# A change to a kernel

A Trainium2 kernel in raw Bass. Each change is traced through the code before it is run; then its result is given, and at the end why.

## The inputs

From the reference program:

~~~python
kernel_name = 'mk_xattn_ffn_d2_seqx_r8_d462a8'
~~~

The reference program's inputs, by name, type and shape:

~~~text
x: float32 [16, 128, 128]
ctx_1024: float32 [16, 128, 128]
L0_xattn_WQ: float32 [128, 128]
L0_xattn_WK: float32 [128, 128]
L0_xattn_WV: float32 [128, 128]
L0_xattn_WO: float32 [128, 128]
L0_xattn_bO: float32 [128]
L0_ffn_rw1: float32 [128, 128]
L0_ffn_rb1: float32 [128]
L0_ffn_rw2: float32 [128, 8]
L0_ffn_rb2: float32 [8]
L0_ffn_ew1: float32 [8, 128, 256]
L0_ffn_eb1: float32 [8, 256]
L0_ffn_ew2: float32 [8, 256, 128]
L0_ffn_eb2: float32 [8, 128]
L1_xattn_Wq: float32 [128, 128]
L1_xattn_bq: float32 [128]
L1_xattn_Wk: float32 [128, 128]
L1_xattn_bk: float32 [128]
L1_xattn_Wv: float32 [128, 128]
L1_xattn_bv: float32 [128]
L1_xattn_Wo: float32 [128, 128]
L1_xattn_bo: float32 [128]
L1_ffn_sim_matrix: float32 [128, 16]
L1_ffn_gates: float32 [16]
L1_ffn_q_proj: float32 [16, 128, 128]
L1_ffn_k_proj: float32 [16, 128, 128]
L1_ffn_v_proj: float32 [16, 128, 128]
L1_ffn_o_proj: float32 [16, 128, 128]
~~~

## The kernel

This version passes the check below. Parts that the changes do not touch are left out, as marked.

~~~python
import concourse.bass as bass
from concourse import mybir
from contextlib import ExitStack
import numpy as np
F32, F32R, BF16 = mybir.dt.float32, mybir.dt.float32r, mybir.dt.bfloat16
ALU = mybir.AluOpType
ACT = mybir.ActivationFunctionType
AX = mybir.AxisListType
B, S, D = 16, 128, 128
H, HD = 16, 8
KD = 4
QUADS, PER = 4, 4
SLOTS = 32
NEGMAX = 24
E0, H0 = 8, 256
HC = H0 // 128
E1 = 16
G, GT = 4, 4
GW = GT * S
EPS = 1e-5
TINY = 1e-24
SCALE = HD ** -0.5
SCALE1 = D ** -0.5
def r2(ap):
    return ap.bitcast(F32)
class Core:
    def __init__(self, nc, ctx):
        self.nc, self.ctx, self.phases = nc, ctx, 0
        self.bank = [ctx.enter_context(nc.psum_tensor(f"bank{i}", [128, 512], F32)) for i in range(8)]
        self.rooms, self.ew_place, self.proj_place = ExitStack(), ExitStack(), ExitStack()
        self.x = self.sb("x_res", [128, B, D])
    def sb(self, name, shape, dt=F32):
        return self.ctx.enter_context(self.nc.sbuf_tensor(name, shape, dt))
    def room(self):
        self.rooms.close()
        return lambda *what: self.at(self.rooms, *what)
    def at(self, stack, name, shape, dt=F32):
        return stack.enter_context(self.nc.sbuf_tensor(f"{name}_{self.phases}", shape, dt))
    def sem(self, name):
        one = self.nc.alloc_semaphore(name=name)
        self.sems.append(one)
        return one
    def phase(self, build, a):
        self.sems = []
        self.phases += 1
        PASSED.append(self.sem(f"passed{self.phases}"))
        build(self.nc, self, a)
        self.nc.clear_and_free_semaphores(self.sems)
        self.nc.all_engine_barrier()
def chain(eng, sem):
    count = [0]
    def link(ins):
        count[0] += 1
        ins.then_inc(sem, 1)
        eng.wait_ge(sem, count[0])
    return link
PASSED = []
def stand(eng, sem, value):
    eng.wait_ge(sem, value)
    eng.sem_inc(PASSED[-1], 1)
def setup(nc, k, a):
    sb, sem = k.sb, k.sem
# ... lines 63 to 70 left out
    k.wrows = nc.dram_tensor("wrows", (G, E1, GW), F32).ap()
# ... lines 72 to 116 left out
    k.weights_in = [nc.alloc_semaphore(name=f"weights_in{n}") for n in range(2)]
# ... lines 118 to 126 left out
        def _(sp):
            for dst, src in loads:
                sp.dma_start(dst, src).then_inc(s_load, 16)
            sp.wait_ge(s_load, 16 * len(loads))
        @block.gpsimd
        def _(pool):
            pool.memset(k.ones[:], 1.0).then_inc(s_pool, 1)
            pool.memset(k.mhalf[:], -0.5).then_inc(s_pool, 1)
            pool.wait_ge(s_pool, 2)
        @block.vector
        def _(dve):
            dve.wait_ge(s_load, 16 * len(loads))
            dve.tensor_copy(k.identr[:], k.ident[:]).then_inc(s_c, 1)
            dve.tensor_copy(k.identb[:], k.ident[:]).then_inc(s_c, 1)
            dve.tensor_copy(k.mask_qk[:], k.mask1[:].unsqueeze(1).broadcast_to([128, PER, S])).then_inc(s_c, 1)
            dve.wait_ge(s_c, 3)
ZEROED = 10
def zero_pads(pool, k, done):
    for n in range(2):
        pool.memset(r2(k.kpad[n][:]), 0.0).then_inc(done, 1)
        pool.memset(r2(k.qpad[n][:]), 0.0).then_inc(done, 1)
        pool.memset(k.vaug[n][:], 0.0).then_inc(done, 1)
    pool.wait_ge(done, 6)
    for n in range(2):
        pool.memset(r2(k.kpad[n][:, :, NEGMAX:NEGMAX + 2]), 1.0).then_inc(done, 1)
        pool.memset(k.vaug[n][:, :, HD], 1.0).then_inc(done, 1)
    pool.wait_ge(done, ZEROED)
def attention_room(k):
    sb = k.room()
# ... lines 156 to 161 left out
    k.qraw = sb("qraw", [128, 2, D])
    k.kvraw = sb("kvraw", [128, 2, 2 * D])
    k.pve = sb("pve", [128, 2, QUADS * S])
    k.rt = sb("rope_tmp", [128, 2, 2, D])
    k.kd = [sb(f"kd{n}", [128, QUADS, S], F32R) for n in range(KD)]
    k.q1 = [sb(f"q1{n}", [128, QUADS, S], F32R) for n in range(2)]
    k.q2 = [sb(f"q2{n}", [128, QUADS, S], F32R) for n in range(2)]
    k.pt = [sb(f"pt{n}", [128, PER, S]) for n in range(QUADS)]
    k.negm = sb("negm", [128, 2, H])
    k.rden = sb("rden", [128, 2, H])
def ffn_room(k, n):
    k.rooms.close()
    k.ew_place.close()
    if n:
        k.proj_place.close()
        k.p1l = [k.at(k.proj_place, f"proj_low{m}", [128, E1, 128], F32R) for m in range(3)]
    else:
        k.ew1l = k.at(k.ew_place, "ew1_low", [128, E0, H0], F32R)
        k.ew2l = k.at(k.ew_place, "ew2_low", [128, E0, HC, D], F32R)
    sb = k.room()
    k.tn, k.tT = sb("t", [128, B, D]), sb("tT", [128, B, S])
    k.stat16, k.mv16, k.rstd16 = sb("stat16", [128, B, 6]), sb("mv16", [128, B, 2]), sb("rstd16", [128, B])
    k.wT, k.wpad = (sb(s, w, F32 if n else F32R) for s, w in (("wT", [128, B * S]), ("wpad", [128, B, 128])))
    k.lg, k.ex, k.sel, k.tmp, k.best = (sb(s, [128, B, E1]) for s in ("logits", "ex", "chosen", "tmp", "best"))
    k.top, k.rn = sb("top", [128, 3, B]), sb("rn", [128, 2, B])
    depth = Z1 if n else 4
    k.hw = [sb(f"hw{m}", [128, GW]) for m in range(2)]
    k.zh, k.zl = ([sb(f"{s}{m}", [128, GW], F32R) for m in range(depth)] for s in ("z_high", "z_low"))
    if n:
        k.p1h = [sb(f"proj_high{m}", [128, E1, 128], F32R) for m in range(4)]
        k.p1l.append(sb("proj_low3", [128, E1, 128], F32R))
        k.wb = [sb(f"wb{m}", [128, GW]) for m in range(RING)]
        k.oh, k.ol = sb("o_high", [128, GW], F32R), sb("o_low", [128, GW], F32R)
        k.pT, k.vt, k.probs = (sb(s, [128, GW]) for s in ("probsT", "v_rows", "probs"))
        k.scaled = [sb(f"scaled{m}", [128, OQ, D]) for m in range(2)]
        k.side = sb("side", [128, GT, D])
        k.qkv = [sb(f"qkv{m}", [128, GW]) for m in range(3)]
        k.nm4 = sb("nm4", [128, 3, GT])
        k.wo16 = sb("w_over_den", [128, 2, GT, E1])
    else:
        k.ew1h, k.ew2h = sb("ew1_high", [128, E0, H0], F32R), sb("ew2_high", [128, E0, HC, D], F32R)
        k.th, k.tl = sb("tT_high", [128, B, S], F32R), sb("tT_low", [128, B, S], F32R)
        k.silu = sb("router_silu", [128, G, GW])
        k.hs, k.yT = [sb(f"hs{m}", [128, GW]) for m in range(2)], sb("yT", [128, GW])
def attention(nc, k, a, n):
    rope = n == 1
    attention_room(k)
    ctxT = a["ctxT"]
    IN, TK, TQ, SC, ST, PV = k.bank[0], k.bank[1], k.bank[2], k.bank[3:5], k.bank[5:7], k.bank[7]
    sem = lambda s: k.sem(f"L{n}_{s}")
    (xn_r, kv_r, kvc_r, xt_r, xtc_r, q_r, qc_r, kpad_r, ktr_r, kd_r, qpad_r, qtr_r, q1_r, vaug_r,
     s_r, max_r, slot_r, rez_r, q2tr_r, q2_r, st_r, exp_r, prob_r, pv_r, pvc_r, otr_r, on_r, ot_r, otc_r, op_r,
     res_r, var_r, rstd_r, kspin_r, khi_r, qspin_r, qhi_r, den_r, slot0_r, stat_r, bias_r, bo_r, qbias_r) = map(sem, (
        "xn", "kv", "kv_copied", "xT", "xT_copied", "q", "q_copied", "kpad", "k_turned", "kd",
        "qpad", "q_turned", "q1", "vaug", "scores", "max", "slots", "rezeroed", "q2_turned", "q2",
        "scoresT", "exp", "probs", "pv", "pv_copied", "pv_turned", "o", "oT", "oT_copied", "outproj",
        "residual", "var", "rstd", "k_spun", "k_high", "q_spun", "q_high", "den", "slot0", "stat",
        "k_bias", "x_bias", "q_bias"))
    kexp_r = [sem(f"kexp{m}") for m in range(2)]
    pads_zero = sem("pads_zero")
    kexp_zero, q2exp_zero = ([sem(f"{s}{m}_zero") for m in range(2)] for s in ("kexp", "q2exp"))
    ctx_in = [sem(f"ctx_in{m}") for m in range(2)]
    q2exp_r = [sem(f"q2exp{m}") for m in range(2)]
    if n:
        prob_r = exp_r
    def early(b, by=2):
        return isinstance(b, int) and b < by
    def steps(eng, step):
        for b in range(-1, KD):
            step(b, b % KD)
        with eng.Fori(1, B // KD - 1) as i:
            for m in range(KD):
                step(i * KD + m, m)
        for b in range(B - KD, B + 2):
            step(b, b % KD)
    def isin(b):
        return not isinstance(b, int) or 0 <= b < B
    with nc.Block() as block:
        @block.sync
        def _(sp):
            def load_ctx(b, par):
                if not early(b):
                    stand(sp, kv_r, b - 1)
                sp.dma_start(k.ctxc[:, par, :], ctxT[:, bass.ds(b * S, S)]).then_inc(ctx_in[par], 16)
            def apart(dst, src, done):
                for j in range(PER):
                    rows = slice(SLOTS * j, SLOTS * (j + 1))
                    sp.dma_start(r2(dst[rows, :, j, :]), r2(src[rows, :, :])).then_inc(done, 16)
            def step(b, m):
                par, p, pp = m % 2, b + 1, 1 - m % 2
                if n == 0 and isinstance(b, int):
                    for dst, src, done in k.load_at.get(b, ()):
                        sp.dma_start(dst, src).then_inc(done, 16)
# ... lines 255 to 273 left out
        def _(pool):
            def step(b, m):
# ... lines 276 to 278 left out
                if isin(s):
                    stand(pool, q2tr_r, s + 1)
                    pool.memset(r2(k.qpad[pp][:, :, NEGMAX:NEGMAX + 2]), 0.0).then_inc(rez_r, 1)
                if isin(b):
                    if not early(b):
# ... lines 284 to 292 left out
                if isin(p):
# ... lines 294 to 301 left out
                    split(pool, k.qpad[pp], src, (0, 1), 2, qhi_r, p, qpad_r)
                if isin(s) and n == 0:
                    for q in range(QUADS):
                        stand(pool, exp_r, QUADS * s + q + 1)
                        pool.affine_select(out=k.pt[q][:], in_=k.pt[q][:], compare_op=ALU.is_ge, fill=0.0, base=0,
                                           pattern=[[0, PER], [1, S]], channel_multiplier=-1).then_inc(prob_r, 1)
                if isinstance(b, int) and b == -1:
                    pool.memset(r2(k.q2exp[0][:]), 0.0).then_inc(q2exp_zero[0], 1)
            zero_pads(pool, k, pads_zero)
            rstd(pool, k, 0, 0, var_r, rstd_r)
            steps(pool, step)
        @block.scalar
        def _(act):
            def exps(s, quads):
                for q in quads:
                    act.wait_ge(st_r, QUADS * s + q + 1)
                    if not early(s, 1):
                        act.wait_ge(pv_r, QUADS * (s - 1) + q + 1)
                    act.activation(k.pt[q][:], ST[q % 2][:], ACT.Exp, scale=SCALE).then_inc(exp_r, 1)
            def step(b, m):
                par, p, pp, s, t = m % 2, b + 1, 1 - m % 2, b - 1, b - 2
                if isin(p):
                    act.wait_ge(kv_r, p + 1)
                    act.wait_ge(xt_r, p + 1)
                    if not early(p):
                        act.wait_ge(kpad_r, 2 * (p - 1))
                        act.wait_ge(vaug_r, p - 1)
                    act.activation(k.kvraw[:, pp, :], IN[:, 0:256], ACT.Copy).then_inc(kvc_r, 1)
                    if not early(p):
                        act.wait_ge(q_r, p - 1)
                    act.activation(k.xnT[:, pp, :], IN[:, 384:512], ACT.Copy).then_inc(xtc_r, 1)
                if isin(t):
                    act.wait_ge(pv_r, QUADS * (t + 1))
                    if not early(t):
                        act.wait_ge(otr_r, t - 1)
                    act.activation(k.pve[:, par, :], PV[:], ACT.Copy).then_inc(pvc_r, 1)
                if isin(p):
                    act.wait_ge(q_r, p + 1)
                    if not early(p):
                        act.wait_ge(qpad_r, 2 * (p - 1))
                    act.activation(k.qraw[:, pp, :], IN[:, 256:384], ACT.Copy).then_inc(qc_r, 1)
                    act.wait_ge(ktr_r, p + 1)
                    if not early(p, KD):
                        act.wait_ge(st_r, QUADS * (p - KD + 1))
                        act.wait_ge(kexp_r[pp], 32 * (p - pp))
                    act.activation(k.kd[(m + 1) % KD][:], TK[:], ACT.Copy).then_inc(kd_r, 1)
                if isin(s):
                    exps(s, (0, 1))
                if isin(t):
                    act.wait_ge(ot_r, t + 1)
                    if not early(t):
                        act.wait_ge(op_r, t - 1)
                    act.activation(k.ot[:, par, :], IN[:, 0:128], ACT.Copy).then_inc(otc_r, 1)
                if isin(s):
                    exps(s, (2, 3))
                if isin(b):
                    act.wait_ge(q2tr_r, b + 1)
                    if not early(b):
                        act.wait_ge(q2exp_r[par], 32 * (b - par))
                    act.activation(k.q2[par][:], TK[:], ACT.Copy).then_inc(q2_r, 1)
                if isin(p):
                    act.wait_ge(qtr_r, p + 1)
                    if not early(p):
                        act.wait_ge(s_r, QUADS * (p - 1))
                    act.activation(k.q1[pp][:], TQ[:], ACT.Copy).then_inc(q1_r, 1)
            steps(act, step)
        @block.vector
        def _(dve):
            def maxima(b, par, quads):
                for q in quads:
                    dve.wait_ge(s_r, QUADS * b + q + 1)
                    dve.tensor_reduce(k.negm[:, par, PER * q:PER * q + PER],
                                      SC[q % 2][:].rearrange("p (h s) -> p h s", s=S), AX.X, ALU.max,
                                      negate=True).then_inc(max_r, 1)
            def step(b, m):
# ... lines 377 to 402 left out
                if isin(b):
# ... lines 404 to 408 left out
                    dve.wait_ge(slot0_r, b + 1)
                    dve.tensor_tensor(slot[:, :, 1], k.negm[:, par, :], r2(slot[:, :, 0]), ALU.subtract)\
                       .then_inc(slot_r, 1)
                if isin(p + 1):
                    normed(dve, k, p + 1, par, k.xn[:, par, :], rstd_r, xn_r, xt_r, b + 1)
                if isin(t):
# ... lines 415 to 417 left out
                    dve.tensor_tensor(xt, IN[:, 128:256], xt, ALU.add).then_inc(res_r, 1)
                if isinstance(b, int) and b == -1:
                    dve.memset(r2(k.kexp[1][:]), 0.0).then_inc(kexp_zero[1], 1)
                if isinstance(b, int) and b == 0:
                    dve.memset(r2(k.q2exp[1][:]), 0.0).then_inc(q2exp_zero[1], 1)
            if n:
                dve.wait_ge(k.weights_in[0], 16 * k.weight_loads[0])
            moments(dve, k, 0, 0, stat_r, var_r)
            dve.memset(r2(k.kexp[0][:]), 0.0).then_inc(kexp_zero[0], 1)
            normed(dve, k, 0, 0, k.xn[:, 0, :], rstd_r, xn_r, None, 0)
            steps(dve, step)
# ... lines 429 to 432 left out
                def pass1(quads):
                    for q in quads:
                        if not early(QUADS * b + q):
                            pe.wait_ge(max_r, QUADS * b + q - 1)
                        if n == 0:
                            pe.matmul(SC[q % 2][:], k.identb[:], k.mask_qk[:], start=True, stop=False,
                                      skip_group_check=True)
                        pe.matmul(SC[q % 2][:], k.q1[par][:, q, :], k.kexp[par][:, q, :, :], start=n == 1,
                                  stop=True, skip_group_check=n == 0).then_inc(s_r, 1)
                def pass2(quads):
                    for q in quads:
                        if not early(QUADS * s + q):
                            pe.wait_ge(exp_r, QUADS * s + q - 1)
                        pe.matmul(ST[q % 2][:], k.kd[(m - 1) % KD][:, q, :], k.q2exp[pp][:, q, :, :], start=True,
                                  stop=True).then_inc(st_r, 1)
# ... lines 448 to 516 left out
def turn(pe, bank, pad, identr, done):
    for q in range(QUADS):
        mm = pe.matmul(bank[:, q * S:q * S + S], pad[:, PER * q:PER * q + PER, :], identr[:], start=True, stop=True)
    mm.then_inc(done, 1)
def split(eng, pad, src, hi, lo, first, count, done):
    s3 = src.rearrange("p (h d) -> p h d", d=HD)
    at = lambda n: pad[:, :, n * HD:n * HD + HD]
    slots = pad[:].rearrange("p h (s d) -> p h s d", d=HD)[:, :, hi[0]:hi[1] + 1:hi[1] - hi[0], :]
    eng.tensor_copy(slots, s3.unsqueeze(2).broadcast_to([128, H, 2, HD])).then_inc(first, 1)
    stand(eng, first, count + 1)
    eng.tensor_tensor(at(lo), s3, r2(at(hi[0])), ALU.subtract).then_inc(done, 2)
def spin(eng, k, src, which, sem, count):
    t1, t2 = k.rt[:, which, 0, :], k.rt[:, which, 1, :]
# ... lines 530 to 542 left out
def tile_of(t, b):
    return t[:, b, :] if isinstance(b, int) else t[:, bass.ds(b, 1), :].rearrange("p a d -> p (a d)")
def rstd(pool, k, b, par, var_r, rstd_r):
    stand(pool, var_r, b + 1)
    pool.tensor_scalar(k.rstd[:, par, :], k.mv[:, par, 1:2], EPS, None, ALU.add).then_inc(rstd_r, 1)
    pool.wait_ge(rstd_r, 2 * b + 1)
    pool.tensor_tensor(k.rstd[:, par, :], k.rstd[:, par, :], k.mhalf[:, 0:1], ALU.pow).then_inc(rstd_r, 1)
def moments(dve, k, b, par, stat_r, var_r):
    dve.bn_stats(k.stat[:, par, :], tile_of(k.x, b)).then_inc(stat_r, 1)
    stand(dve, stat_r, b + 1)
    dve.bn_aggr(k.mv[:, par, :], k.stat[:, par, :]).then_inc(var_r, 1)
def normed(dve, k, b, par, out, rstd_r, xn_r, used, used_at):
    dve.wait_ge(rstd_r, 2 * (b + 1))
    if used is not None and not (isinstance(b, int) and b < 2):
        dve.wait_ge(used, used_at)
    dve.tensor_scalar(out, tile_of(k.x, b), k.mv[:, par, 0:1], k.rstd[:, par, :],
                      ALU.subtract, ALU.mult).then_inc(xn_r, 1)
def after(eng, sem, value):
    if not (isinstance(value, int) and value <= 0):
        eng.wait_ge(sem, value)
def halves(k, n):
    return list(zip(k.p1, k.p1h, k.p1l)) if n else [(k.ew1, k.ew1h, k.ew1l), (k.ew2, k.ew2h, k.ew2l)]
def route(nc, k, n):
    ffn_room(k, n)
# ... lines 567 to 572 left out
    E = E1 if n else E0
    TR, HR, LG = k.bank[0:4], (k.bank[4], k.bank[5], k.bank[7]), k.bank[6]
# ... lines 575 to 580 left out
    with nc.Block() as block:
        @block.sync
        def _(sp):
            if n:
                for g in range(G):
                    sp.wait_ge(out_r, g + 1)
                    sp.dma_start(k.wrows[g], k.wT[0:E1, g * GW:(g + 1) * GW]).then_inc(rows_r, 16)
                sp.wait_ge(rows_r, 16 * G)
        @block.gpsimd
        def _(pool):
# ... lines 591 to 598 left out
            if n:
# ... lines 600 to 606 left out
                pool.tensor_tensor(k.sn[:], k.sim[:], k.nrm[:, 1, :], ALU.mult).then_inc(sn_r, 1)
            for i, (whole, high, low) in enumerate(weights):
                pool.wait_ge(high_r, i + 1)
                pool.tensor_tensor(low[:], whole[:], r2(high[:]), ALU.subtract).then_inc(low_r, 1)
            if n == 0:
                for g in range(G):
                    pool.wait_ge(th_r, g + 1)
                    pool.tensor_tensor(group(k.tl, g), group(k.tT, g), r2(group(k.th, g)), ALU.subtract).then_inc(tl_r, 1)
        @block.vector
        def _(dve):
# ... lines 617 to 619 left out
            def stats(g):
                for b in range(g * GT, (g + 1) * GT):
                    dve.bn_stats(k.stat16[:, b, :], k.x[:, b, :]).then_inc(stat_r, 1)
                for b in range(g * GT, (g + 1) * GT):
                    dve.wait_ge(stat_r, b + 1)
                    dve.bn_aggr(k.mv16[:, b, :], k.stat16[:, b, :]).then_inc(mv_r, 1)
            def norm(g):
                dve.wait_ge(mv_r, GT * (g + 1))
                dve.wait_ge(rstd_r, g + 1)
                for b in range(g * GT, (g + 1) * GT):
                    dve.tensor_scalar(k.tn[:, b, :], k.x[:, b, :], k.mv16[:, b, 0:1], k.rstd16[:, b:b + 1],
                                      ALU.subtract, ALU.mult).then_inc(t_r, 1)
            stats(0)
            for g in range(1, G):
                stats(g)
                norm(g - 1)
            norm(G - 1)
            dve.memset(k.wpad[:] if n else r2(k.wpad[:]), 0.0).then_inc(pad_r, 1)
            if n == 0:
                rows = lambda first: k.ident[:, first:first + E].unsqueeze(2).broadcast_to([128, E, 128])
# ... lines 640 to 652 left out
            if n:
                dve.wait_ge(rn_r, 1)
                link(dve.tensor_tensor(lg, raw, wide(k.rn[:, 0, :]), ALU.mult))
                link(dve.tensor_tensor(lg, lg, k.sig[:].unsqueeze(1).broadcast_to([128, B, E]), ALU.subtract))
            else:
                link(dve.tensor_tensor(lg, raw, k.rb2[:].unsqueeze(1).broadcast_to([128, B, E]), ALU.add))
# ... lines 659 to 673 left out
            if n:
# ... lines 675 to 680 left out
                top = k.rn[:, 1, :]
            dve.tensor_tensor(ex, lg, wide(top), ALU.subtract).then_inc(for_exp, 1)
            dve.wait_ge(exped, 1)
            link(dve.tensor_tensor(ex, ex, sel, ALU.mult))
# ... lines 685 to 690 left out
            else:
                link(dve.tensor_copy(k.wpad[:, :, 0:E], ex))
                dve.tensor_tensor(k.wpad[:, :, E:2 * E], ex, r2(k.wpad[:, :, 0:E]), ALU.subtract).then_inc(wpad_r, 1)
        @block.scalar
        def _(act):
            act.wait_ge(k.weights_in[n], 16 * k.weight_loads[n])
            for whole, high, _ in weights:
                act.activation(high[:], whole[:], ACT.Copy).then_inc(high_r, 1)
            if n:
                act.wait_ge(sq_r, 1)
                act.activation(k.sig[:], k.gates[:], ACT.Exp, scale=-1.0).then_inc(gate_r, 1)
            for g in range(G):
                act.wait_ge(tt_r, GT * (g + 1))
                act.activation(flat(group(k.tT, g)), TR[g][:], ACT.Copy).then_inc(ttc_r, 1)
            if n == 0:
                for g in range(G):
                    act.wait_ge(hr_r, g + 1)
                    act.activation(k.silu[:, g, :], HR[g % 3][:], ACT.Silu, bias=k.rb1[:]).then_inc(hrc_r, 1)
                for g in range(G):
                    act.activation(flat(group(k.th, g)), TR[g][:], ACT.Copy).then_inc(th_r, 1)
            act.wait_ge(for_exp, 1)
            act.activation(ex, ex, ACT.Exp).then_inc(exped, 1)
            for g in range(G):
                act.wait_ge(turned, g + 1)
                act.activation(k.wT[:, g * GW:(g + 1) * GW], TR[g][:], ACT.Copy).then_inc(out_r, 1)
        @block.tensor
        def _(pe):
            def logits(g):
                for t in range(GT):
                    b = g * GT + t
                    rows = k.silu[:, g, t * S:(t + 1) * S] if n == 0 else k.tT[:, b, :]
                    pe.wait_ge(hrc_r if n == 0 else ttc_r, g + 1)
                    if n:
                        pe.wait_ge(sn_r, 1)
                    pe.matmul(LG[:, b * E:(b + 1) * E], rows, k.sn[:] if n else k.rw2[:], start=True, stop=True)\
                      .then_inc(lg_r, 1)
            if n:
                pe.wait_ge(sq_r, 1)
                pe.matmul(LG[:, 0:E1], k.ones[:], k.sq[:], start=True, stop=True).then_inc(n2_r, 1)
            for g in range(G):
                for t in range(GT):
                    b = g * GT + t
                    pe.wait_ge(t_r, b + 1)
                    pe.transpose(TR[g][:, t * S:t * S + S], k.tn[:, b, :], k.ident[:]).then_inc(tt_r, 1)
            for g in range(G + 1):
                if n == 0 and g < G:
                    pe.wait_ge(ttc_r, g + 1)
                    after(pe, hrc_r, g - 2)
                    pe.matmul(HR[g % 3][:], k.rw1[:], flat(group(k.tT, g)), start=True, stop=True).then_inc(hr_r, 1)
                if g > 1:
                    logits(g - 2)
            logits(G - 1)
            pe.wait_ge(wpad_r, 1)
            if n == 0:
                pe.wait_ge(th_r, G)
            for g in range(G):
                for t in range(GT):
                    at = TR[g][:, t * S:t * S + S]
                    if n:
                        mm = pe.transpose(at, k.wpad[:, g * GT + t, :], k.ident[:])
                    else:
                        mm = pe.matmul(at, k.wpad[:, g * GT + t, :], k.identr[:], start=True, stop=True)
                mm.then_inc(turned, 1)
RING, Z1, AHEAD, OQ = 8, 6, 3, 4
ATTEND_AT = (1, 4, 8)
UNITS_AT = {e: ((1, e - 9),) for e in range(9, E1)} | {E1: ((1, 7), (1, 8))} | {e: ((2, e + 9),) for e in range(0, 7)}
LATE = tuple(UNITS_AT[e][0] for e in range(0, 7))
UNITS = GT * E1 // OQ
BY_ACT = (1, 3, 5, 9, 11, 13)
BY_DVE = tuple(u for u in range(UNITS) if u not in BY_ACT)
def three(pe, out, w, x, first, last):
    (wh, wl), (xh, xl) = w, x
    pe.matmul(out, wh, xh, start=first, stop=False)
    pe.matmul(out, wl, xh, start=False, stop=False)
    return pe.matmul(out, wh, xl, start=False, stop=last)
def experts0(nc, k):
    sem = lambda s: k.sem(f"X0_{s}")
    WB, U, Y, T = k.bank[0:2], k.bank[2:4], k.bank[4], k.bank[5]
    wb_r, u_r, silu_r, hw_r, high_r, low_r, down_r, y_r, yc_r, yt_r, res_r = map(sem, (
        "wB", "up", "silu", "weighted", "high", "low", "down", "y", "y_copied", "yT", "residual"))
    N = E0 * HC
    LAG, Z = 4, 4
    def groups(eng, body):
        body(0)
        with eng.Fori(1, G) as g:
            body(g)
        body(G)
    with nc.Block() as block:
        def low(eng, v):
            eng.tensor_tensor(k.zl[v % Z][:], k.hw[v % 2][:], r2(k.zh[v % Z][:]), ALU.subtract).then_inc(low_r, 1)
        @block.gpsimd
        def _(pool):
            with pool.Fori(0, G) as g:
                for v in range(N):
                    u = g * N + v
                    pool.wait_ge(high_r, u + 1)
                    low(pool, v)
        @block.vector
        def _(dve):
            def body(g):
                for v in range(N):
                    u = g * N + v
                    if v == LAG + 4 and not (isinstance(g, int) and g == 0):
                        dve.wait_ge(yt_r, g)
                        xg = k.x[:, bass.ds((g - 1) * GT, GT), :]
                        dve.tensor_tensor(xg, T[:].rearrange("p (t d) -> p t d", d=D), xg, ALU.add).then_inc(res_r, 1)
                    if isinstance(g, int) and g == G:
                        continue
                    e, c = v // HC, v % HC
                    if c == 0:
                        after(dve, wb_r, g * E0 + e + 1)
                    after(dve, silu_r, u + 1)
                    after(dve, low_r, u - 1)
                    dve.tensor_tensor(k.hw[c][:], k.hs[c][:], WB[e % 2][:], ALU.mult).then_inc(hw_r, 1)
            groups(dve, body)
        @block.scalar
        def _(act):
            def body(g):
                def high(u, v):
                    if isinstance(g, int) and u < 0:
                        return
                    act.wait_ge(hw_r, u + 1)
                    after(act, down_r, u + 1 - Z)
                    act.activation(k.zh[v % Z][:], k.hw[v % 2][:], ACT.Copy).then_inc(high_r, 1)
                for v in range(N):
                    u = g * N + v
                    if v == LAG and not (isinstance(g, int) and g == 0):
                        act.wait_ge(y_r, g)
                        act.activation(k.yT[:], Y[:], ACT.Copy).then_inc(yc_r, 1)
                    if not (isinstance(g, int) and g == G):
                        e, c = v // HC, v % HC
                        after(act, u_r, u + 1)
                        after(act, hw_r, u - 1)
                        act.activation(k.hs[c][:], U[c][:], ACT.Silu, bias=k.eb1[:, e, c:c + 1]).then_inc(silu_r, 1)
                    if not (isinstance(g, int) and g == G and v):
                        high(u - 1, (v - 1) % N)
            groups(act, body)
        @block.tensor
        def _(pe):
            def body(g):
                first, end = isinstance(g, int) and g == 0, isinstance(g, int) and g == G
                def down(v, u):
                    e, c = v // HC, v % HC
                    if v == 0:
                        if not first:
                            stand(pe, yc_r, g)
                        pe.matmul(Y[:], k.eb2[0:2 * E0, :], r2(k.wT[0:2 * E0, bass.ds(g * GW, GW)]), start=True, stop=False)
                    pe.wait_ge(low_r, u + 1)
                    three(pe, Y[:], (k.ew2h[:, e, c, :], k.ew2l[:, e, c, :]), (k.zh[v % Z][:], k.zl[v % Z][:]),
                          False, v == N - 1).then_inc(down_r, 1)
                for v in range(N):
                    u = g * N + v
                    e, c = v // HC, v % HC
                    if not end:
                        if c == 0:
                            after(pe, hw_r, u - 2)
                            pe.matmul(WB[e % 2][:], k.sel0[:, e, :], k.wT[:, bass.ds(g * GW, GW)], start=True,
                                      stop=True).then_inc(wb_r, 1)
                        after(pe, silu_r, u - 1)
                        at = slice(c * 128, (c + 1) * 128)
                        three(pe, U[c][:], (k.ew1h[:, e, at], k.ew1l[:, e, at]),
                              (k.th[:, bass.ds(g * GT, GT), :], k.tl[:, bass.ds(g * GT, GT), :]), True, True)\
                            .then_inc(u_r, 1)
                    if v < LAG and not first:
                        down(N - LAG + v, u - LAG)
                        if v == LAG - 1:
                            pe.wait_ge(down_r, g * N)
                            pe.sem_inc(y_r, 1)
                    if v >= LAG and not end:
                        down(v - LAG, u - LAG)
                    if v == LAG + 2 and not first:
                        pe.wait_ge(yc_r, g)
                        after(pe, res_r, g - 1)
                        for t in range(GT):
                            mm = pe.transpose(T[:, t * S:t * S + S], k.yT[:, t * S:t * S + S], k.ident[:])
                        mm.then_inc(yt_r, 1)
            groups(pe, body)
def experts1(nc, k, a):
    sem = lambda s: k.sem(f"X1_{s}")
    QKV, OUT, A, M = k.bank[0:3], k.bank[3:5] + k.bank[7:8], k.bank[5], k.bank[6]
    wb_r = [sem(f"wB{m}") for m in range(RING)]
    (z_r, high_r, low_r, used_r, qc_r, kc_r, vc_r, s_r, max_r, exp_r, den_r, wo_r, pt_r, ptc_r, vn_r, vnc_r, o_r,
     oh_r, ol_r, y_r, yd_r, chain_r, ya_r, side_r, sidechain_r, put_r, sent_r) = map(sem, (
        "weighted", "high", "low", "used", "q_copied", "k_copied", "v_copied", "scores", "max", "exp", "den",
        "w_over_den", "probsT", "probsT_copied", "v_turned", "v_rows", "o", "o_high", "o_low", "out", "out_by_dve",
        "out_chain", "out_by_act", "side", "side_chain", "put", "sent"))
    N, Z = E1, Z1
    tile = lambda x, t: x[:, t * S:t * S + S]
    split3 = lambda x: x.rearrange("p (t s) -> p t s", s=S)
    def units_of(mine, g, u):
        return len(mine) * g + sum(m < u for m in mine)
    def units_done(eng, n):
        g, u = divmod(n, UNITS)
        if u in BY_DVE:
            eng.wait_ge(yd_r, units_of(BY_DVE, g, u) + 1)
        else:
            eng.wait_ge(ya_r, units_of(BY_ACT, g, u) + 1)
    def steps(weigh, attend, unit, evacuate):
        for v in range(AHEAD):
            weigh(v)
        for g in range(G + 1):
            for e in range(N + 1):
                if g < G and e < N and g * N + e + AHEAD < G * N:
                    weigh(g * N + e + AHEAD)
                if g < G and e == N:
                    evacuate(g)
                if g and e in ATTEND_AT:
                    attend(g - 1, ATTEND_AT.index(e))
                for lag, u in UNITS_AT.get(e, ()):
                    if g >= lag:
                        unit(g - lag, u)
        for _, u in LATE:
            unit(G - 1, u)
    with nc.Block() as block:
        @block.sync
        def _(sp):
            def send(g):
                sp.wait_ge(put_r, GT * (g + 1))
                sp.dma_start(a["out"][:, g * GT:(g + 1) * GT, :], k.x[:, g * GT:(g + 1) * GT, :]).then_inc(sent_r, 16)
            for v in range(G * N):
                g, e = divmod(v, N)
                if v >= RING:
                    sp.wait_ge(z_r, v - RING + 1)
                sp.dma_start(k.wb[v % RING][:], k.wrows[g, e].partition_broadcast(128)).then_inc(wb_r[v % RING], 16)
                if e == N - 1 and g > 1:
                    send(g - 2)
            send(G - 2)
            send(G - 1)
            sp.wait_ge(sent_r, 16 * G)
        @block.gpsimd
        def _(pool):
            chained = [0]
            def weigh(v):
                pool.wait_ge(high_r, v + 1)
                after(pool, used_r, v + 1 - Z)
                pool.tensor_tensor(k.zl[v % Z][:], k.hw[v % 2][:], r2(k.zh[v % Z][:]), ALU.subtract).then_inc(low_r, 1)
            def unit(g, u):
                if u not in BY_ACT:
                    return
                t, q = divmod(u, GT)
                n = units_of(BY_ACT, g, u)
                fresh = all(m // GT != t for m in BY_ACT if m < u)
                pool.wait_ge(ya_r, n + 1)
                part = k.scaled[n % 2]
                side = k.side[:, t, :]
                if fresh:
                    after(pool, put_r, GT * (g - 1) + t + 1)
                for c in range(1 if fresh else 0, OQ):
                    after(pool, sidechain_r, chained[0])
                    before = part[:, 0, :] if fresh and c == 1 else side
                    pool.tensor_tensor(side, before, part[:, c, :], ALU.add).then_inc(sidechain_r, 1)
                    chained[0] += 1
                pool.wait_ge(sidechain_r, chained[0])
                pool.sem_inc(side_r, 1)
            def nothing(*_):
                return None
            steps(weigh, nothing, unit, nothing)
        @block.vector
        def _(dve):
            chained = [0]
            def weigh(v):
                g, e = divmod(v, N)
                dve.wait_ge(wb_r[v % RING], 16 * (v // RING + 1))
                after(dve, low_r, v - 1)
                src = k.tT[:, g * GT:(g + 1) * GT, :].rearrange("p t s -> p (t s)")
                dve.tensor_tensor(k.hw[v % 2][:], src, k.wb[v % RING][:], ALU.mult).then_inc(z_r, 1)
            def evacuate(g):
                dve.wait_ge(used_r, N * (g + 1))
                after(dve, s_r, g)
                dve.tensor_copy(k.qkv[1][:], QKV[1][:]).then_inc(kc_r, 1)
            def attend(g, stage):
                if stage == 0:
                    dve.wait_ge(s_r, g + 1)
                    dve.tensor_reduce(k.nm4[:, 0, :], split3(A[:]), AX.X, ALU.max, negate=True).then_inc(max_r, 1)
                if stage == 1:
                    dve.wait_ge(exp_r, GT * (g + 1))
                    dve.reciprocal(k.nm4[:, 2, :], k.nm4[:, 1, :]).then_inc(den_r, 1)
                    dve.wait_ge(den_r, g + 1)
                    after(dve, put_r, GT * (g - 1))
                    dve.tensor_tensor(k.wo16[:, g % 2], k.ex[:, g * GT:(g + 1) * GT, :],
                                      k.nm4[:, 2, :].unsqueeze(2).broadcast_to([128, GT, E1]), ALU.mult).then_inc(wo_r, 1)
                if stage == 2:
                    dve.wait_ge(oh_r, g + 1)
                    after(dve, y_r, UNITS * g)
                    dve.tensor_tensor(k.ol[:], A[:], r2(k.oh[:]), ALU.subtract).then_inc(ol_r, 1)
            def unit(g, u):
                t, q = divmod(u, GT)
                xt = k.x[:, g * GT + t, :]
                if u in BY_DVE:
                    dve.wait_ge(y_r, UNITS * g + u + 1)
                    dve.wait_ge(wo_r, g + 1)
                    for c in range(OQ):
                        after(dve, chain_r, chained[0])
                        e = OQ * q + c
                        dve.scalar_tensor_tensor(xt, tile(OUT[(UNITS * g + u) % 3], c), k.wo16[:, g % 2, t, e:e + 1], xt, ALU.mult, ALU.add)\
                           .then_inc(chain_r, 1)
                        chained[0] += 1
                    dve.wait_ge(chain_r, chained[0])
                    dve.sem_inc(yd_r, 1)
                if q == GT - 1:
                    dve.wait_ge(side_r, units_of(BY_ACT, g, u + 1))
                    dve.wait_ge(chain_r, chained[0])
                    dve.tensor_tensor(xt, xt, k.side[:, t, :], ALU.add).then_inc(put_r, 1)
            steps(weigh, attend, unit, evacuate)
        @block.scalar
        def _(act):
            def weigh(v):
                act.wait_ge(z_r, v + 1)
                after(act, used_r, v + 1 - Z)
                act.activation(k.zh[v % Z][:], k.hw[v % 2][:], ACT.Copy).then_inc(high_r, 1)
            def evacuate(g):
                act.wait_ge(used_r, N * (g + 1))
                after(act, s_r, g)
                act.activation(k.qkv[0][:], QKV[0][:], ACT.Copy, scale=SCALE1).then_inc(qc_r, 1)
                after(act, vn_r, g)
                act.activation(k.qkv[2][:], QKV[2][:], ACT.Copy).then_inc(vc_r, 1)
            def attend(g, stage):
                if stage == 0:
                    act.wait_ge(vn_r, g + 1)
                    after(act, o_r, g)
                    act.activation(k.vt[:], M[:], ACT.Copy).then_inc(vnc_r, 1)
                    act.wait_ge(max_r, g + 1)
                    for t in range(GT):
                        act.activation(tile(k.probs, t), tile(A, t), ACT.Exp, bias=k.nm4[:, 0, t:t + 1],
                                       accum_out=k.nm4[:, 1, t:t + 1]).then_inc(exp_r, 1)
                if stage == 1:
                    act.wait_ge(pt_r, g + 1)
                    act.activation(k.pT[:], M[:], ACT.Copy).then_inc(ptc_r, 1)
                if stage == 2:
                    act.wait_ge(o_r, g + 1)
                    after(act, y_r, UNITS * g)
                    act.activation(k.oh[:], A[:], ACT.Copy).then_inc(oh_r, 1)
            def unit(g, u):
                if u not in BY_ACT:
                    return
                t, q = divmod(u, GT)
                n = units_of(BY_ACT, g, u)
                act.wait_ge(y_r, UNITS * g + u + 1)
                act.wait_ge(wo_r, g + 1)
                after(act, side_r, n - 1)
                for c in range(OQ):
                    e = OQ * q + c
                    mm = act.activation(k.scaled[n % 2][:, c, :], tile(OUT[(UNITS * g + u) % 3], c), ACT.Identity,
                                        scale=k.wo16[:, g % 2, t, e:e + 1])
                mm.then_inc(ya_r, 1)
            steps(weigh, attend, unit, evacuate)
        @block.tensor
        def _(pe):
            def attend(g, stage):
                if stage == 0:
                    pe.wait_ge(qc_r, g + 1)
                    pe.wait_ge(kc_r, g + 1)
                    after(pe, ol_r, g)
                    for t in range(GT):
                        mm = pe.matmul(tile(A, t), tile(k.qkv[0], t), tile(k.qkv[1], t), start=True, stop=True)
                    mm.then_inc(s_r, 1)
                    pe.wait_ge(vc_r, g + 1)
                    after(pe, ptc_r, g)
                    for t in range(GT):
                        mm = pe.transpose(tile(M, t), tile(k.qkv[2], t), k.ident[:])
                    mm.then_inc(vn_r, 1)
                if stage == 1:
                    pe.wait_ge(exp_r, GT * (g + 1))
                    pe.wait_ge(vnc_r, g + 1)
                    for t in range(GT):
                        mm = pe.transpose(tile(M, t), tile(k.probs, t), k.ident[:])
                    mm.then_inc(pt_r, 1)
                if stage == 2:
                    pe.wait_ge(ptc_r, g + 1)
                    for t in range(GT):
                        mm = pe.matmul(tile(A, t), tile(k.vt, t), tile(k.pT, t), start=True, stop=True)
                    mm.then_inc(o_r, 1)
            def unit(g, u):
                t, q = divmod(u, GT)
                n = UNITS * g + u
                pe.wait_ge(ol_r, g + 1)
                if n >= 3:
                    units_done(pe, n - 3)
                four = slice(OQ * q, OQ * q + OQ)
                three_by(pe, OUT[(UNITS * g + u) % 3][:], (tile(k.oh, t), tile(k.ol, t)), (k.p1h[3][:, four, :], k.p1l[3][:, four, :]))\
                    .then_inc(y_r, 1)
            def qkv(v):
                g, e = divmod(v, N)
                if e == 0:
                    after(pe, qc_r, g)
                    after(pe, kc_r, g)
                    after(pe, vc_r, g)
                pe.wait_ge(low_r, v + 1)
                for bank, high, low in zip(QKV, k.p1h, k.p1l):
                    mm = three(pe, bank[:], (high[:, e, :], low[:, e, :]), (k.zh[v % Z][:], k.zl[v % Z][:]),
                               e == 0, e == N - 1)
                mm.then_inc(used_r, 1)
            for g in range(G + 1):
                for e in range(N + 1):
                    if g < G and e < N:
                        qkv(g * N + e)
                    if g and e in ATTEND_AT:
                        attend(g - 1, ATTEND_AT.index(e))
                    for lag, u in UNITS_AT.get(e, ()):
                        if g >= lag:
                            unit(g - lag, u)
            for _, u in LATE:
                unit(G - 1, u)
def three_by(pe, out, x, w):
    (xh, xl), (wh, wl) = x, w
    pe.matmul(out, xh, wh, start=True, stop=False)
    pe.matmul(out, xh, wl, start=False, stop=False)
    return pe.matmul(out, xl, wh, start=False, stop=True)
def program(nc, a):
    with ExitStack() as ctx:
        k = Core(nc, ctx)
        k.phase(setup, a)
        k.phase(lambda nc, k, a: attention(nc, k, a, 0), a)
        k.phase(lambda nc, k, a: route(nc, k, 0), a)
        k.phase(lambda nc, k, a: experts0(nc, k), a)
        k.phase(lambda nc, k, a: attention(nc, k, a, 1), a)
        k.phase(lambda nc, k, a: route(nc, k, 1), a)
        k.phase(experts1, a)
        for place in (k.rooms, k.ew_place, k.proj_place):
            place.close()
def host(inputs):
    f = lambda x: np.ascontiguousarray(np.asarray(x))
    i = {n: np.asarray(v) for n, v in inputs.items()}
    o = {"x": i["x"].transpose(1, 0, 2), "ctxT": i["ctx_1024"].transpose(2, 0, 1).reshape(D, B * S)}
    for n, (q, kk, v, w, bo) in enumerate((("L0_xattn_WQ", "L0_xattn_WK", "L0_xattn_WV", "L0_xattn_WO", "L0_xattn_bO"),
                                    ("L1_xattn_Wq", "L1_xattn_Wk", "L1_xattn_Wv", "L1_xattn_Wo", "L1_xattn_bo"))):
        o |= {f"wqT{n}": i[q].T, f"wkT{n}": i[kk].T, f"wvT{n}": i[v].T, f"woT{n}": i[w].T, f"bo{n}": i[bo].reshape(D)}
    o |= {"bq": i["L1_xattn_bq"].reshape(D), "bk": i["L1_xattn_bk"].reshape(D), "bv": i["L1_xattn_bv"].reshape(D)}
    for n in ("rw1", "rb1", "rw2", "ew1", "eb1", "ew2", "eb2"):
        o[n] = i["L0_ffn_" + n]
    o["rb1"] = o["rb1"].reshape(D, 1)
    o["rb2"] = i["L0_ffn_rb2"].reshape(E0)
    o["ew1"] = o["ew1"].transpose(1, 0, 2)
    o["eb1"] = o["eb1"].reshape(E0, HC, 128).transpose(2, 0, 1)
    o["ew2"] = o["ew2"].reshape(E0, HC, 128, D).transpose(2, 0, 1, 3)
    o["sim"], o["gates"] = i["L1_ffn_sim_matrix"], i["L1_ffn_gates"]
    for n, p in enumerate("qkvo"):
        o[f"proj{n}"] = i[f"L1_ffn_{p}_proj"].transpose(1, 0, 2)
    o["c_ident"] = np.eye(128, dtype=np.float32)
    o["c_iota"] = np.tile(E1 - np.arange(E1, dtype=np.float32), (128, 1))
# ... lines 1131 to 1136 left out
def kernel(**inputs):
    import concourse.bacc as bacc
    from concourse.bass_utils import run_bass_kernel_spmd
    nc = bacc.Bacc("TRN2", target_bir_lowering=False, num_devices=1)
    arrays = host(inputs)
    a = {n: nc.dram_tensor(f"in_{n}", v.shape, mybir.dt.from_np(v.dtype), kind="ExternalInput").ap()
         for n, v in arrays.items()}
    a["out"] = nc.dram_tensor("out_y", (S, B, D), F32, kind="ExternalOutput").ap()
    program(nc, a)
    r = run_bass_kernel_spmd(nc, [{f"in_{n}": v for n, v in arrays.items()}], core_ids=[0])
    return r.results[0]["out_y"].transpose(1, 0, 2)
~~~

## The check

Each version is built for the chip and then run in the instruction-level simulator with its race detector on. The run must end, and the outputs must be finite and agree with the reference within bounds. A version can fail by a data race, a semaphore race, a deadlock, NaN or inf, wrong values, a read of memory that it has not written, or a refusal by the build. The simulator fills memory that was never written with NaN and refuses most reads of bytes that still belong to an earlier tile.

## Change 1, to the kernel above

~~~diff
--- before.py
+++ after.py
@@ -191,7 +191,7 @@
         k.p1h = [sb(f"proj_high{m}", [128, E1, 128], F32R) for m in range(4)]
         k.p1l.append(sb("proj_low3", [128, E1, 128], F32R))
         k.wb = [sb(f"wb{m}", [128, GW]) for m in range(RING)]
-        k.oh, k.ol = sb("o_high", [128, GW], F32R), sb("o_low", [128, GW], F32R)
+        k.oh, k.ol = ([sb(f"{s}{m}", [128, GW], F32R) for m in range(2)] for s in ("o_high", "o_low"))
         k.pT, k.vt, k.probs = (sb(s, [128, GW]) for s in ("probsT", "v_rows", "probs"))
         k.scaled = [sb(f"scaled{m}", [128, OQ, D]) for m in range(2)]
         k.side = sb("side", [128, GT, D])
@@ -751,10 +751,10 @@
                     else:
                         mm = pe.matmul(at, k.wpad[:, g * GT + t, :], k.identr[:], start=True, stop=True)
                 mm.then_inc(turned, 1)
-RING, Z1, AHEAD, OQ = 8, 6, 3, 4
+RING, Z1, AHEAD, OQ = 6, 6, 3, 4
 ATTEND_AT = (1, 4, 8)
 UNITS_AT = {e: ((1, e - 9),) for e in range(9, E1)} | {E1: ((1, 7), (1, 8))} | {e: ((2, e + 9),) for e in range(0, 7)}
-LATE = tuple(UNITS_AT[e][0] for e in range(0, 7))
+LEFT = ((9,), (10, 11), (12, 13, 14, 15))
 UNITS = GT * E1 // OQ
 BY_ACT = (1, 3, 5, 9, 11, 13)
 BY_DVE = tuple(u for u in range(UNITS) if u not in BY_ACT)
@@ -888,18 +888,22 @@
     def steps(weigh, attend, unit, evacuate):
         for v in range(AHEAD):
             weigh(v)
-        for g in range(G + 1):
+        for g in range(G):
             for e in range(N + 1):
-                if g < G and e < N and g * N + e + AHEAD < G * N:
+                if e < N and g * N + e + AHEAD < G * N:
                     weigh(g * N + e + AHEAD)
-                if g < G and e == N:
+                if e == N:
                     evacuate(g)
                 if g and e in ATTEND_AT:
                     attend(g - 1, ATTEND_AT.index(e))
                 for lag, u in UNITS_AT.get(e, ()):
                     if g >= lag:
                         unit(g - lag, u)
-        for _, u in LATE:
+        for stage, left in enumerate(LEFT):
+            attend(G - 1, stage)
+            for u in left:
+                unit(G - 2, u)
+        for u in range(UNITS):
             unit(G - 1, u)
     with nc.Block() as block:
         @block.sync
@@ -971,8 +975,8 @@
                                       k.nm4[:, 2, :].unsqueeze(2).broadcast_to([128, GT, E1]), ALU.mult).then_inc(wo_r, 1)
                 if stage == 2:
                     dve.wait_ge(oh_r, g + 1)
-                    after(dve, y_r, UNITS * g)
-                    dve.tensor_tensor(k.ol[:], A[:], r2(k.oh[:]), ALU.subtract).then_inc(ol_r, 1)
+                    after(dve, y_r, UNITS * (g - 1))
+                    dve.tensor_tensor(k.ol[g % 2][:], A[:], r2(k.oh[g % 2][:]), ALU.subtract).then_inc(ol_r, 1)
             def unit(g, u):
                 t, q = divmod(u, GT)
                 xt = k.x[:, g * GT + t, :]
@@ -1018,8 +1022,8 @@
                     act.activation(k.pT[:], M[:], ACT.Copy).then_inc(ptc_r, 1)
                 if stage == 2:
                     act.wait_ge(o_r, g + 1)
-                    after(act, y_r, UNITS * g)
-                    act.activation(k.oh[:], A[:], ACT.Copy).then_inc(oh_r, 1)
+                    after(act, y_r, UNITS * (g - 1))
+                    act.activation(k.oh[g % 2][:], A[:], ACT.Copy).then_inc(oh_r, 1)
             def unit(g, u):
                 if u not in BY_ACT:
                     return
@@ -1067,7 +1071,7 @@
                 if n >= 3:
                     units_done(pe, n - 3)
                 four = slice(OQ * q, OQ * q + OQ)
-                three_by(pe, OUT[(UNITS * g + u) % 3][:], (tile(k.oh, t), tile(k.ol, t)), (k.p1h[3][:, four, :], k.p1l[3][:, four, :]))\
+                three_by(pe, OUT[(UNITS * g + u) % 3][:], (tile(k.oh[g % 2], t), tile(k.ol[g % 2], t)), (k.p1h[3][:, four, :], k.p1l[3][:, four, :]))\
                     .then_inc(y_r, 1)
             def qkv(v):
                 g, e = divmod(v, N)
@@ -1080,16 +1084,20 @@
                     mm = three(pe, bank[:], (high[:, e, :], low[:, e, :]), (k.zh[v % Z][:], k.zl[v % Z][:]),
                                e == 0, e == N - 1)
                 mm.then_inc(used_r, 1)
-            for g in range(G + 1):
+            for g in range(G):
                 for e in range(N + 1):
-                    if g < G and e < N:
+                    if e < N:
                         qkv(g * N + e)
                     if g and e in ATTEND_AT:
                         attend(g - 1, ATTEND_AT.index(e))
                     for lag, u in UNITS_AT.get(e, ()):
                         if g >= lag:
                             unit(g - lag, u)
-            for _, u in LATE:
+            for stage, left in enumerate(LEFT):
+                attend(G - 1, stage)
+                for u in left:
+                    unit(G - 2, u)
+            for u in range(UNITS):
                 unit(G - 1, u)
 def three_by(pe, out, x, w):
     (xh, xl), (wh, wl) = x, w
~~~

### Trace

1. Hunks in order.
 - `ffn_room`: `k.oh` and `k.ol` become lists of two [128, 512] F32R tiles, named `o_high0/1` and `o_low0/1`.
 - Constants: `RING` goes from 8 to 6 (tiles `k.wb`, semaphores `wb_r`). `LATE` goes and `LEFT` arrives.
 - `steps` (pool, DVE, ACT): the g = 4 trip is replaced by a tail of `attend(3, stage)` with units of group 2, then all units of group 3.
 - DVE and ACT stage 2: the `y_r` threshold drops to `UNITS * (g - 1)`, and the tiles are indexed by `g % 2`.
 - PE unit: reads `k.oh[g % 2]`, `k.ol[g % 2]`.
 - PE loop: the same tail as in `steps`.

2. Space and names. Two `wb` tiles go, 2 × 2048 = 4096 bytes per partition. `oh` and `ol` gain one tile each, +4096. The net is zero. The generator yields exactly two lists for the two targets. `LATE` had two users, in `steps` and in the PE loop, and both are rewritten; `experts1` is printed whole. The users of `k.oh` and `k.ol` are ACT's write, DVE's write and read, and `three_by`, all indexed. Dtypes and engines of these operands stay as they were, SBUF for outputs and bank A as the PSUM input.

3. Does the tail run every unit once, in order? `UNITS` is 16. For g = 3 the loop runs units (1, 9..15) at e = 0..6, then (2, 0..6) at e = 9..15, and (2, 7), (2, 8) at e = 16. `LEFT` gives (2, 9), then 10 and 11, then 12..15; the last loop gives (3, 0..15). All are present and ascending, so `units_of`, `n % 3` and `chained` keep their counts. Stages 0 to 2 of attend(3) each occur once; `weigh` and `evacuate` had no work at g = 4.

4. Ring of six: can two DMAs share one semaphore in flight? SP waits `z_r, v - RING + 1` before load v. Load 6 waits z_r ≥ 1, which follows DVE's read of `wb[0]`, itself after `wb_r[0] >= 16`. So load 0 has fully landed, and DVE's threshold for v = 6 is 32. For v = 63, slot 3, the wait is z_r ≥ 58, which is weigh(57), the previous user of slot 3. The Trainium skill's DMA page warns of an early count when two in-flight DMAs share a semaphore; here they never overlap.

5. Can `send` starve the smaller ring? After v = 47, which needs weigh(41) at g = 2, e = 6, SP waits put_r ≥ 4. That comes from unit(0, 15) in the same step e = 6, needing no load beyond 41. After v = 63, SP waits put_r ≥ 8 from unit(1, 15) at g = 3, e = 6, where weigh(57) suffices. No cycle exists through SP. Sends of groups 2 and 3 wait for put_r 12 and 16, produced by the tail in t order.

6. `oh`/`ol` reuse. Does the weaker wait allow an overwrite? For g = 0 and 1 the threshold is −16 and 0, so `after` skips; slots 0 and 1 are fresh. For g = 2, slot 0 needs y_r ≥ 16, all units of group 0. For g = 3, slot 1 needs y_r ≥ 32, all units of group 1. `y_r` sits on the last matmul of a unit, and the skill's TensorE page says MATMULs complete in program order, so the count proves all earlier reads done. In the other direction, unit(2, 12..15) waits `ol_r, 3` and reads slot 0 while attend(3, 2) writes slot 1. unit(3, 0) waits ol_r ≥ 4, which follows oh_r ≥ 4. Both writes precede the reads.

7. Tail, stage 0. PE waits qc_r 4, kc_r 4 and ol_r 3, then writes A, and writes M after vc_r 4 and ptc_r 3. The copies come from evacuate(3) on used_r 64, which qkv(63) gave at e = 15, and DVE and ACT execute it before anything that needs the tail. Bank A was last read by ol of group 2, closed by ol_r 3. ACT writes `vt` after vn_r 4 and o_r 3, then exps after max_r 4. PE issues unit(2, 9) after (2, 6) is done by DVE, at e = 15. ACT's unit(2, 9) waits y_r 42, wo_r 3 and side_r 14 (n = 15); Pool's unit(2, 5) has raised side_r to 15. Pool's `fresh` wait is put_r 7, from unit(1, 11).

8. Stage 1. PE waits exp_r 16 and vnc_r 4, both issued by ACT ahead of its own unit(2, 9). ACT's later `ptc` waits pt_r 4, which PE issues after unit(2, 9). PE's unit 10 needs (2, 7), and 11 needs (2, 8), both by DVE at e = 16 and ahead of DVE's attend(3, 0). DVE's `wo16[1]` write waits put_r ≥ 8. Is a reader of slot 1 left? Group 1's puts wait for DVE's chain and for Pool's side sums, which follow ACT's scaling, so none remains. Group 2 uses slot 0, untouched. At unit(2, 11) DVE waits side_r 17, supplied by ACT's and Pool's unit(2, 11), n = 16; ACT runs that before its stage 2.

9. Stage 2. Could DVE's wait on oh_r 4 block PE's evacuations? PE issues unit 11 and then the o matmuls after ptc_r 4. Its write to A follows exp_r 16, and exp followed max_r 4, so both readers of the scores are finished; no bank conflict arises. ACT copies `oh[1]` on o_r 4, y_r 32; DVE then reads A on oh_r 4, so ACT and DVE do not overlap on bank 5. PE's unit 12 needs (2, 9) by ACT, 13 needs (2, 10), 14 needs (2, 11) by ACT, and 15 needs (2, 12), which DVE runs after stage 2. None of stage 2's waits depends on units 12 to 15, so the order has no cycle.

10. Group 3. PE's unit 48 needs (2, 13), 49 needs (2, 14), 50 needs (2, 15); DVE, ACT and Pool hold the same order. DVE and ACT wait wo_r 4, already given. `scaled[n % 2]` keeps side_r ≥ n − 1. OUT banks 3, 4 and 7 keep the n − 3 rule. `side` waits put_r 8 + t + 1. The final put gives 16 and SP sends, so the outputs are complete.

11. Other tiles in the tail: `probs` is rewritten after ACT waited pt_r 3; `pT` and `vt` after o_r 3 in stage 0; `nm4[:, 1]` after max_r 4, behind DVE's den_r wait and division. Relative order of attend stages on each engine is unchanged.

12. The arithmetic per element and the chain order into x are the same, so values should not move. No fault was found. The riskiest access is the write of `oh[1]`/`ol[1]` for group 3 while units of group 2 are pending; it is closed by `after(act, y_r, UNITS * (g - 1))` and its DVE twin with the `g % 2` index. The forecast is a pass.

Verdict before the run: it passes the check (chance of passing: 95 in 100).

### Result

The version passed the check. It also gave the right result on a Trainium2 chip.

## Why change 1 passed

A near version deadlocked:

~~~text
DeadlockException: Deadlock detected!
simulate(): machine quiescent with 12 timeline(s) still parked — deadlock:
  Core 0: DVE waits for ACT, ACT waits for PE, PE waits for DVE.
  The program has branches, so an instruction said to be still to come may never run.
  Core 0: DVE is stuck at I-8742 (EventSemaphore, just before kernel.py:979): X1_o_high (Sem128) is 3 and must be >= 4. ACT I-9287 (Activation, kernel.py:1026) would add 1, but ACT is stuck at it.
[cut]
~~~

From that version to this one:

~~~diff
--- before.py
+++ after.py
@@ -192,5 +192,5 @@
         k.p1l.append(sb("proj_low3", [128, E1, 128], F32R))
         k.wb = [sb(f"wb{m}", [128, GW]) for m in range(RING)]
-        k.oh, k.ol = sb("o_high", [128, GW], F32R), sb("o_low", [128, GW], F32R)
+        k.oh, k.ol = ([sb(f"{s}{m}", [128, GW], F32R) for m in range(2)] for s in ("o_high", "o_low"))
         k.pT, k.vt, k.probs = (sb(s, [128, GW]) for s in ("probsT", "v_rows", "probs"))
         k.scaled = [sb(f"scaled{m}", [128, OQ, D]) for m in range(2)]
@@ -752,5 +752,5 @@
                         mm = pe.matmul(at, k.wpad[:, g * GT + t, :], k.identr[:], start=True, stop=True)
                 mm.then_inc(turned, 1)
-RING, Z1, AHEAD, OQ = 8, 6, 3, 4
+RING, Z1, AHEAD, OQ = 6, 6, 3, 4
 ATTEND_AT = (1, 4, 8)
 UNITS_AT = {e: ((1, e - 9),) for e in range(9, E1)} | {E1: ((1, 7), (1, 8))} | {e: ((2, e + 9),) for e in range(0, 7)}
@@ -976,6 +976,6 @@
                 if stage == 2:
                     dve.wait_ge(oh_r, g + 1)
-                    after(dve, y_r, UNITS * g)
-                    dve.tensor_tensor(k.ol[:], A[:], r2(k.oh[:]), ALU.subtract).then_inc(ol_r, 1)
+                    after(dve, y_r, UNITS * (g - 1))
+                    dve.tensor_tensor(k.ol[g % 2][:], A[:], r2(k.oh[g % 2][:]), ALU.subtract).then_inc(ol_r, 1)
             def unit(g, u):
                 t, q = divmod(u, GT)
@@ -1023,6 +1023,6 @@
                 if stage == 2:
                     act.wait_ge(o_r, g + 1)
-                    after(act, y_r, UNITS * g)
-                    act.activation(k.oh[:], A[:], ACT.Copy).then_inc(oh_r, 1)
+                    after(act, y_r, UNITS * (g - 1))
+                    act.activation(k.oh[g % 2][:], A[:], ACT.Copy).then_inc(oh_r, 1)
             def unit(g, u):
                 if u not in BY_ACT:
@@ -1072,5 +1072,5 @@
                     units_done(pe, n - 3)
                 four = slice(OQ * q, OQ * q + OQ)
-                three_by(pe, OUT[(UNITS * g + u) % 3][:], (tile(k.oh, t), tile(k.ol, t)), (k.p1h[3][:, four, :], k.p1l[3][:, four, :]))\
+                three_by(pe, OUT[(UNITS * g + u) % 3][:], (tile(k.oh[g % 2], t), tile(k.ol[g % 2], t)), (k.p1h[3][:, four, :], k.p1l[3][:, four, :]))\
                     .then_inc(y_r, 1)
             def qkv(v):
~~~

The version holds because stage 2 of group 3 no longer needs units of group 2 that come after it in program order. In the new tail, `attend(G - 1, 2)` runs before `LEFT`'s last entry, units 12 to 15 of group 2.

ACT now waits `after(act, y_r, UNITS * (g - 1))`, that is y_r ≥ 32: all of group 1, the previous readers of slot 1. The pending units of group 2 read slot 0 through `k.oh[g % 2]`.

The near version had the same tail but one `oh`/`ol` pair, with `after(act, y_r, UNITS * g)`, that is y_r ≥ 48. PE could reach only 47. Its unit 15 (n = 47) calls `units_done(pe, n - 3)` for unit (2, 12), which is in `BY_DVE`, and DVE runs that unit only after its own stage 2. There DVE stood at `dve.wait_ge(oh_r, g + 1)`.

The message shows that ring: "DVE waits for ACT, ACT waits for PE, PE waits for DVE", with `X1_o_high` 3 and needing 4. Its printed part gives no y_r value; 47 is traced from the code. The rule comes from the code: each engine executes its waits in program order.

In the kernel before the change, the g = 4 trip ran group 2's units 9 to 15 through `UNITS_AT` at e = 0 to 6, before stage 2 of group 3 at e = 8, so `UNITS * g` was safe there (`LATE` held group 3's units 9 to 15).

The trace in hindsight. Steps 6 and 9 decided it: step 6 takes y_r ≥ 32 with slots 0 and 1, and step 9 notes that unit 15 needs (2, 12), "which DVE runs after stage 2", and that stage 2 waits on none of units 12 to 15. The edge from unit 15 to (2, 12) was in the near version's ring too; the wait y_r ≥ 48, absent here, closed it. Recounts agree: z_r ≥ 58 for load 63, side_r 17 at unit (2, 11), +4096 and −4096 bytes. The pass settles, for the simulator run, the doubts on the smaller ring, reuse of `oh`/`ol` and bank A. The chip run gave right values. No verdict step rested on a left-out line.

To carry over. When work on an in-order engine is moved behind a stage, recount each wait threshold in that stage against the work still pending on every engine; if the buffer reuse wait covers moved work that itself needs an engine's work behind that stage's waits, the order deadlocks, and a second buffer with a threshold one group lower, as here, is one cure.
